# Two gated attention layers with routed experts over eight sequences

A Trainium2 kernel in raw Bass, and a series of changes to it. Each change is traced through the code, then its result is given.

The kernel runs two attention layers over eight sequences of 128 tokens, each followed by routed expert blocks, with operands split into high and low parts. The tensor engine writes many results into the two PSUM banks of `MB`, used in the order of `RING`: `take` checks that order and waits for the reader of the use two places earlier, and `done` counts the use in `full`. The second layer's score tiles rotate through `SP`, `TP` and `OC`, counted by `slot_full`. The vector engine takes maxima, shifts queries and normalises, the scalar engine applies exponentials and makes high parts, GPSIMD does bias and statistics work, and the sync engine moves heads through DRAM. Semaphores order all five engines.

## The inputs

The reference program's inputs, by name, type and shape:

~~~text
x: float32 [8, 128, 128]
ctx_1024: float32 [8, 128, 128]
mask_BxS2_bf0: bool [8, 128]
g_xattn: float32 [2]
g_ffn: float32 [2]
L0_xattn_Wq: float32 [128, 1024]
L0_xattn_Wk: float32 [128, 1024]
L0_xattn_Wv: float32 [128, 1024]
L0_xattn_Wo: float32 [1024, 128]
L0_xattn_bo: float32 [128]
L0_ffn_gate_w: float32 [12, 128]
L0_ffn_expert_bias: float32 [12]
L0_ffn_w1: float32 [8, 256, 128]
L0_ffn_w2: float32 [8, 128, 256]
L1_xattn_Wq: float32 [128, 128]
L1_xattn_bq: float32 [128]
L1_xattn_Wk: float32 [128, 128]
L1_xattn_bk: float32 [128]
L1_xattn_Wv: float32 [128, 128]
L1_xattn_bv: float32 [128]
L1_xattn_Wo: float32 [128, 128]
L1_xattn_bo: float32 [128]
L1_ffn_router_w: float32 [128, 8]
L1_ffn_router_b: float32 [8]
L1_ffn_routed_w1: float32 [8, 128, 64]
L1_ffn_routed_w3: float32 [8, 128, 64]
L1_ffn_routed_w2: float32 [8, 64, 128]
L1_ffn_shared_w1: float32 [2, 128, 64]
L1_ffn_shared_w3: float32 [2, 128, 64]
L1_ffn_shared_w2: float32 [2, 64, 128]
~~~

## The kernel

This version passes the check below. Parts that the changes do not touch are left out, as marked.

~~~python
import math
from contextlib import ExitStack
import numpy as np
import concourse.bass as bass
from concourse import mybir
F32 = mybir.dt.float32
F32R = mybir.dt.float32r
BF16 = mybir.dt.bfloat16
U8 = mybir.dt.uint8
ALU = mybir.AluOpType
ACT = mybir.ActivationFunctionType
X = mybir.AxisListType.X
P = 128
B = 8
T = B * P
HALF = T // 2
HB = B // 2
H4 = 4
G = 4
DH0 = 64
SCALE0 = DH0 ** -0.5
DH1 = 8
# ... lines 23 to 27 left out
STEPS = 2 * G
UNITS = 2 * STEPS
N0 = 2 * E0F
N1 = 2 * C1
MASKED = -float(2 ** 100)
EPS = 1e-5
def pair1(n):
    return (n % C1 - 1) % C1
def ring_order():
    uses = [("k", 0, 0), ("k", 0, 1), ("t", 0, 0), ("v", 0, 0), ("q", 0, 0), ("q", 0, 1), ("v", 0, 1)]
    for u in range(UNITS):
        s = u // 2 + 1
        if s < STEPS:
            uses += ([("k", s, 0), ("q", s, 0), ("k", s, 1)] if u % 2 == 0 else
                     [("q", s, 1), ("v", s, 0), ("v", s, 1)])
        uses += {4: [("t", 0, 1)], 12: [("t", 1, 0)], 13: [("l", 0, 0)], 14: [("k1", 0), ("k1", 1)],
                 15: [("v1", 0), ("v1", 1)]}.get(u, [])
        uses += {8: [("y0", 0, 0)], 9: [("y0", 0, 1)]}.get(u, [])
    for n in range(N0):
        uses += {0: [("y0", 1, 0)], 1: [("y0", 1, 1)], 5: [("t", 1, 1)], 6: [("l", 0, 1)], 10: [("t", 2, 0)],
                 11: [("q1", 0)]}.get(n, [])
    for b in range(B):
        uses.append(("m", b))
        uses += {0: [("t", 2, 1)], 6: [("y1", 0, 0), ("y1", 0, 1)]}.get(b, [])
        uses.append(("o", b - 2) if b > 1 else ("w", b))
        uses += [("q1", 1)] if b == 0 else []
    uses += [("o", B - 2), ("t", 3, 0), ("o", B - 1), ("l", 1, 0)]
    uses += [("y1", 1, 0), ("y1", 1, 1), ("g", 0), ("t", 3, 1)]
    for n in range(1, N1):
        if pair1(n) < C1 - 1:
            uses.append(("b", n))
        uses += {2: [("l", 1, 1)], 4: [("g", 1)]}.get(n, [])
    return uses
RING = ring_order()
USE = {name: k for k, name in enumerate(RING)}
AREAS = [("s", 0, 0), ("s", 0, 1)]
# ... lines 64 to 66 left out
AREA = {name: k for k, name in enumerate(AREAS)}
def build(nc, x, ctxT, mask, g_x, g_f, w0, wo0, bo0, gw0, gb0, f0w1, f0w2,
          wqk1, bqk1, wv1, bv1, wo1, bo1, gw1, gb1, f1w13, f1w2,
          ident, causal, k_rows, zeros, col_sel, pairs, rev0, rev1, out):
    with ExitStack() as ctx:
        def sb(name, shape, dt=F32):
            return ctx.enter_context(nc.sbuf_tensor(name, shape, dt))
        def sem(name):
            return ctx.enter_context(nc.semaphore(name))
# ... lines 76 to 115 left out
        v0 = arena_f[:, 4 * T:6 * T].rearrange("p (s b n) -> p s b n", s=2, b=HB)
        v1pad = arena_f[:, 0:4 * T].rearrange("p (b i n) -> p b i n", b=B, i=4)
        S_sb = sb("S_sb", [P, 2, H4, P])
        PT = sb("PT", [P, 2, H4, P])
        nmax = sb("nmax", [P, 2, H4])
        sumT = sb("sumT", [P, 4, 32])
        rsumT = sb("rsumT", [P, 2, 4])
        R = sb("R", [P, 2 * P])
        oT = sb("oT", [P, 8, HALF])
        PT1 = [flat.rearrange("p (j i q) -> p j i q", j=4, i=4) for flat in (
            oT[:, 0:4, :].rearrange("p a t -> p (a t)"), oT[:, 4:8, :].rearrange("p a t -> p (a t)"), arena_f[:, 4 * T:6 * T])]
        wo_sb = sb("wo_sb", [P, 8, P])
        w1_raw = sb("w1_raw", [P, 256])
        w1_hi = sb("w1_hi", [P, 256], F32R)
        w1_lo = sb("w1_lo", [P, 256], F32R)
        wv1_sb = sb("wv1_sb", [P, P])
        wo1_sb = sb("wo1_sb", [P, P])
        bqk = sb("bqk", [P, 2])
        q1_hi = sb("q1_hi", [P, HALF], F32R)
        q1_lo = sb("q1_lo", [P, HALF], F32R)
        v1f = sb("v1f", [P, B, P])
        NM = sb("NM", [P, P])
# ... lines 138 to 157 left out
        row_dram = nc.dram_tensor("row_dram", (2, P, T), F32, kind="Internal").ap()
        k_dram = nc.dram_tensor("k_dram", (16, 24, T), F32, kind="Internal").ap()
        q_dram = nc.dram_tensor("q_dram", (2, 16, 24, HALF), F32, kind="Internal").ap()
        SP, TP, OC, MB = (ctx.enter_context(nc.psum_tensor(n, [P, 2, 512], F32)) for n in ("SP", "TP", "OC", "MB"))
        SLOT = [SP, TP, OC]
        def half(h):
            return slice(HALF * h, HALF * (h + 1))
        def seqs(h):
            return slice(HB * h, HB * (h + 1))
        def batch(b):
            return slice(P * b, P * (b + 1))
        def by_seq(ap):
            return ap.rearrange("p (b k) -> p b k", b=HB)
        def nth(n, h):
            return 2 * n + h + 1
        def area(*name):
            return AREA[name] % 3, AREA[name] // 3
# ... lines 175 to 191 left out
        stat, rstds, normed_, hi_, lo_, flat_, biased, res = (
            sem(n) for n in ("stat", "rstd", "xn", "xhi", "xlo", "xflat", "biased", "res"))
        diff, ediff, gated = ([sem(f"{n}{i}") for i in range(2)] for n in ("diff", "ediff", "gated"))
        h_full, hid_done, y_full, added = (sem(n) for n in ("h_full", "hid_done", "y_full", "added"))
        k1_his, k1_los, v1_done, v1_clear, v1_pad, k_moved = (
            sem(n) for n in ("k1_his", "k1_los", "v1_done", "v1_clear", "v1_pad", "k_moved"))
        warm_set = sem("warm_set")
        row_made, row_sent, row_moved = sem("row_made"), sem("row_sent"), sem("row_moved")
        k_sent, q_sent = sem("k_sent"), [sem("q_sent0"), sem("q_sent1")]
        q1_his, q1_los = sem("q1_his"), sem("q1_los")
        q_moved = [sem(f"q_moved{i}") for i in range(4)]
        slot_full = [sem(f"slot_full{i}") for i in range(3)]
        maxed1, shifted1, expd1, o_sum1, o_done1 = (
            sem(n) for n in ("maxed1", "shifted1", "expd1", "o_sum1", "o_done1"))
        gate_hi, gate_lo, pairs_done, in_pairs = sem("gate_hi"), sem("gate_lo"), sem("pairs_done"), sem("in_pairs")
        h1_full, silu1, up1, y1_full = (sem(n) for n in ("h1_full", "silu1", "up1", "y1_full"))
        fin, stored = sem("fin"), sem("stored")
        order = {e: [sem(f"{e}_order"), 0] for e in ("dve", "pool")}
        def link(eng, name, ins):
            c = order[name]
            c[1] += 1
            ins.then_inc(c[0], 1)
            eng.wait_ge(c[0], c[1])
        def ring(name):
            return MB[:, USE[name] % 2, :]
        def wait_full(eng, name):
            eng.wait_ge(full[USE[name] % 2], USE[name] // 2 + 1)
        def ring_read(kind, a, b=0):
            return {"k": (k_ready, 2 * a + b + 1), "q": (q_ready, 2 * a + b + 1), "v": (v_ready, 2 * a + b + 1),
                    "t": (flat_, nth(a // 2, b)) if a % 2 else (lo_, nth(a, b)), "l": (logit_in, nth(a, b)),
                    "y0": (res, 2 * a + b + 1), "y1": (res, 4 + 2 * a + b + 1),
                    "k1": (k1_los, a + 1), "v1": (v1_done, a + 1), "q1": (q1_los, a + 1),
                    "m": (shifted1, a + 1), "o": (o_done1, a + 1), "g": (gate_lo, a + 1),
                    "b": (up1, 2 * a + 2)}[kind]
        def area_read(kind, b, j):
            return (maxed1 if kind == "s" else expd1), 2 * b + j + 1
        block = ctx.enter_context(nc.Block())
        @block.sync
        def _(sp):
            def spread(dst, src, n, s):
                sp.dma_start(dst, src.rearrange("(a t) -> a t", a=1).to_broadcast([P, n])).then_inc(s, 16)
            xt = x.rearrange("b t d -> t b d")
            sp.dma_start(x_sb[:, seqs(0), :], xt[:, seqs(0), :]).then_inc(in_x[0], 16)
# ... lines 235 to 238 left out
            sp.dma_start(x_sb[:, seqs(1), :], xt[:, seqs(1), :]).then_inc(in_x[1], 16)
            sp.dma_start(ctx_f[:, half(1)], ctxT[:, half(1)]).then_inc(in_ctx[1], 16)
            sp.dma_start(w0_raw[:, 1], w0[1]).then_inc(in_w0[1], 16)
            sp.dma_start(k_rows_sb[:], k_rows).then_inc(in_rows, 16)
# ... lines 243 to 246 left out
            for g in range(2, G):
                sp.wait_ge(*((w_first, 2) if g == 2 else (w_lo, 2)))
                sp.dma_start(w0_raw[:, g % 2], w0[g]).then_inc(in_w0[g % 2], 16)
            sp.dma_start(wo_sb[:], wo0.rearrange("c p n -> p c n")).then_inc(in_wo, 16)
# ... lines 251 to 260 left out
            spread(bv1_sb[:], bv1, P, in_wv1)
            sp.dma_start(wo1_sb[:], wo1).then_inc(in_wv1, 16)
            spread(col_sel_sb[:].rearrange("p i n -> p (i n)"), col_sel, 4 * P, in_wv1)
            sp.dma_start(gw_sb[1][:], gw1).then_inc(in_r1, 16)
            spread(gb_sb[1][:], gb1, E1, in_r1)
            spread(rev_sb[1][:], rev1, E1, in_r1)
            def send_heads(dram, c, src, sent):
                sp.dma_start(dram[:, DH1 * c:DH1 * (c + 1), :], src.bitcast(F32)).then_inc(sent, 16)
            def place_heads(dst, dram, tok, moved):
                for j in range(4):
                    sp.dma_start(dst[32 * j:32 * j + 24, :, tok].bitcast(F32),
                                 dram.rearrange("(j i) r t -> j r i t", j=4)[j]).then_inc(moved, 16)
            sp.wait_ge(row_made, 2)
            for n in range(2):
                sp.dma_start(row_dram[n], f1_r[:, n, 0:T].bitcast(F32)).then_inc(row_sent, 16)
            sp.wait_ge(row_sent, 32)
            wait_full(sp, ("v", STEPS - 1, 1))
            for n, dst in enumerate((k1s, q1s)):
                for j in range(4):
                    sp.dma_start(dst[32 * j + 24:32 * j + 32].bitcast(F32),
                                 row_dram[n].rearrange("(j i r) t -> j r i t", j=4, i=4)[j]).then_inc(row_moved, 16)
            sp.wait_ge(scores, UNITS)
            spread(v1pad.rearrange("p b i n -> p (b i n)"), zeros, 4 * T, v1_clear)
            sp.wait_ge(k1_los, 2)
            for c, src in enumerate((k1_hi, k1_lo, k1_hi)):
                send_heads(k_dram, c, src, k_sent)
            sp.wait_ge(k_sent, 48)
            place_heads(k1s, k_dram, slice(0, T), k_moved)
            sp.wait_ge(f0_los, 4)
            sp.dma_start(ew_raw[:, 0:2 * P * C1].rearrange("p (e n) -> p e n", e=C1), f1w13.rearrange("e p n -> p e n")
                         ).then_inc(in_f1, 16)
            sp.wait_ge(v1_done, 2)
            sp.dma_start(pair_raw, pairs).then_inc(in_pairs, 16)
            sp.dma_start(f1_w2[:], f1w2.rearrange("e p n -> p e n")).then_inc(in_f1w2, 16)
            for h in range(2):
                sp.wait_ge(q1_his, h + 1)
                send_heads(q_dram[h], 0, q1_hi[:], q_sent[h])
                send_heads(q_dram[h], 1, q1_hi[:], q_sent[h])
                sp.wait_ge(q1_los, h + 1)
                send_heads(q_dram[h], 2, q1_lo[:], q_sent[h])
                sp.wait_ge(q_sent[h], 48)
                for w in range(2):
                    tok = slice(2 * P * w, 2 * P * (w + 1))
                    place_heads(q1s[:, :, half(h)][:, :, tok], q_dram[h][:, :, tok], slice(0, 2 * P), q_moved[2 * h + w])
            ot = out.rearrange("b t d -> t b d")
            for k in range(4):
                sp.wait_ge(fin, k + 1)
                sp.dma_start(ot[:, 2 * k:2 * k + 2, :], xn[:, 2 * k:2 * k + 2, :]).then_inc(stored, 16)
            sp.wait_ge(stored, 64)
        @block.gpsimd
        def _(pool):
            g = nc.gpsimd
            def const(dst, value):
                g.memset(dst, value).then_inc(consts, 1)
            def rstd_of(n, h):
                pool.wait_ge(stat, nth(n, h))
                if n == h == 0:
                    pool.wait_ge(consts, 1)
                link(pool, "pool", g.tensor_scalar(var_eps[:, seqs(h)], mv[:, seqs(h), 1], EPS, None, ALU.add))
                g.tensor_tensor(rstd[:, seqs(h)], var_eps[:, seqs(h)], neg_half[:, seqs(h)], ALU.pow
                                ).then_inc(rstds, 1)
# ... lines 322 to 326 left out
            def split_f0(piece):
                sl = slice(512 * piece, 512 * (piece + 1))
                pool.wait_ge(f0_his, piece + 1)
                g.tensor_tensor(f0_lo[:, sl], ew_raw[:, sl], f0_hi[:, sl].bitcast(F32), ALU.subtract
                                ).then_inc(f0_los, 1)
            def split_f1(piece):
                sl = slice(320 * piece, 320 * (piece + 1))
                pool.wait_ge(f1_his, piece + 1)
                g.tensor_tensor(f1_lo[:, sl], ew_raw[:, sl], f1_hi[:, sl].bitcast(F32), ALU.subtract
                                ).then_inc(f1_los, 1)
            def add_bias(n, h):
                pool.wait_ge(normed_, HB * nth(n, h))
                pool.wait_ge(bog_done, 2)
                g.tensor_tensor(x_sb[:, seqs(h), :], x_sb[:, seqs(h), :],
                                bog[:, n // 2].unsqueeze(1).to_broadcast([P, HB, P]), ALU.add).then_inc(biased, 1)
            def shift(u, b):
                pool.wait_ge(maxed, 2 * u + b + 1)
                g.tensor_tensor(S_sb[:, b], S_sb[:, b], nmax[:, b].unsqueeze(2).to_broadcast([P, H4, P]), ALU.add
                                ).then_inc(shifted, 1)
            def best_difference(n, h):
                pool.wait_ge(diff[n], h + 1)
                g.tensor_tensor(rs[:, 3, :], euler[:], rs[:, 2, :], ALU.pow).then_inc(ediff[n], 1)
            g.memset(warm_sb[:], 0.0).then_inc(warm_set, 1)
            const(neg_half[:], -0.5)
            g.memset(k1_lo.bitcast(F32), 0.0).then_inc(row_made, 1)
            rstd_of(0, 0)
            const(euler[:], math.e)
# ... lines 354 to 365 left out
            for u in range(UNITS):
                shift(u, 0)
                shift(u, 1)
                for hook in hooks.get(u, ()):
                    hook()
            rstd_of(1, 1)
            best_difference(0, 1)
            rstd_of(2, 0)
            add_bias(2, 0)
            rstd_of(2, 1)
            hooks = {0: [lambda: add_bias(2, 1)], 2: [lambda: split_f1(0), lambda: split_f1(1)],
                     3: [lambda: split_f1(2), lambda: split_f1(3)], 7: [lambda: rstd_of(3, 0)]}
            for b in range(B):
                for hook in hooks.get(b, ()):
                    hook()
            best_difference(1, 0)
            rstd_of(3, 1)
            best_difference(1, 1)
        @block.scalar
        def _(act):
            sc = nc.scalar
            def split_ctx(h):
                act.wait_ge(in_ctx[h], 16)
                sc.activation(ctxT_hi[:, half(h)], ctx_f[:, half(h)], ACT.Copy).then_inc(ctx_hi, 1)
            def split_w0(gr, part):
                sl = slice(0, 512) if part == 0 else slice(512, 768)
                act.wait_ge(in_w0[gr % 2], 16 * (gr // 2 + 1))
                sc.activation(w0_hi[:, gr, sl], w0_raw[:, gr % 2, sl], ACT.Copy).then_inc(w_hi, 1)
            def split_f0(piece):
                sl = slice(512 * piece, 512 * (piece + 1))
                act.wait_ge(in_f0, 16)
                sc.activation(f0_hi[:, sl], ew_raw[:, sl], ACT.Copy).then_inc(f0_his, 1)
            def split_f1(piece):
                sl = slice(320 * piece, 320 * (piece + 1))
                act.wait_ge(in_f1, 16)
                if piece == 0:
                    act.wait_ge(k_sent, 48)
                sc.activation(f1_hi[:, sl], ew_raw[:, sl], ACT.Copy).then_inc(f1_his, 1)
            def split_w1(j):
                sl = slice(P * j, P * (j + 1))
                act.wait_ge(in_w1, 32)
                sc.activation(w1_hi[:, sl], w1_raw[:, sl], ACT.Copy, scale=SCALE1 if j == 0 else 1.0
                              ).then_inc(w1_his, 1)
            def xnT_hi_copy(n, h):
                name = ("t", n, h)
                wait_full(act, name)
                sc.activation(xnT_hi[:, half(h)], ring(name), ACT.Copy).then_inc(hi_, 1)
            def queries0(s, p):
                name = ("q", s, p)
# ... lines 415 to 434 left out
            def exp0(u, b):
                act.wait_ge(turned, 2 * u + b + 1)
                if u:
                    act.wait_ge(o_full, u)
                sc.activation(PT[:, b], TP[:, b, :].rearrange("p (h q) -> p h q", h=H4), ACT.Exp).then_inc(expd, 1)
            def keys1(h):
                name = ("k1", h)
                wait_full(act, name)
                act.wait_ge(bqk_done, 1)
                act.wait_ge(row_sent, 32)
                sc.activation(k1_hi[:, half(h)], ring(name), ACT.Identity, bias=bqk[:, 1:2]).then_inc(k1_his, 1)
            def key_rows():
                act.wait_ge(in_rows, 16)
                act.wait_ge(row_made, 1)
                sc.activation(k1_hi, k1_lo.bitcast(F32), ACT.Identity, bias=k_rows_sb[:, 0:1]).then_inc(row_made, 1)
            def queries1(h):
                name = ("q1", h)
                wait_full(act, name)
                if h:
                    act.wait_ge(q_sent[0], 48)
                sc.activation(q1_hi[:], ring(name), ACT.Identity, bias=bqk[:, 0:1]).then_inc(q1_his, 1)
            def values1(h, i):
                act.wait_ge(v1_done, h + 1)
# ... lines 458 to 461 left out
            def silu0(n, c):
                act.wait_ge(h_full, 2 * n + c + 1)
                if n > 1:
                    act.wait_ge(y_full, n - 1)
                bank = (SP, TP)[n % 2]
                sc.activation(hid[:, n % 2, c, :], bank[:, c, :], ACT.Silu).then_inc(hid_done, 1)
            def exp1(b, j):
                slot, k = area("t", b, j)
                act.wait_ge(slot_full[slot], k + 1)
                if b > 2:
                    wait_full(act, ("o", b - 3))
                elif b == j == 0:
                    act.wait_ge(full[USE["y0", 1, 1] % 2], USE["y0", 1, 1] // 2 + 1)
                ins = sc.activation(PT1[b % 3][:, 2 * j:2 * j + 2], SLOT[slot][:].rearrange("p j (i q) -> p j i q", i=4),
                                    ACT.Exp)
                ins.then_inc(expd1, 1)
            def silu_1(n):
                act.wait_ge(h1_full, n + 1)
                if n > 1:
                    act.wait_ge(up1, 2 * (n - 1))
                bank = (OC, SP)[n % 2]
                sc.activation(hid[:, n % 2, 0, :], bank[:, 0, :], ACT.Silu).then_inc(silu1, 1)
            def gates_hi(h):
                name = ("g", h)
                wait_full(act, name)
                if h:
                    act.wait_ge(up1, 2 * C1)
                else:
                    act.wait_ge(q_sent[1], 48)
                sc.activation(gateT_hi, ring(name)[0:E1, :], ACT.Copy).then_inc(gate_hi, 1)
            def pair_rows():
                act.wait_ge(in_pairs, 16)
                sc.activation(pair_sel, pair_raw, ACT.Copy).then_inc(pairs_done, 1)
            act.dma_start(ctx_f[:, half(0)], ctxT[:, half(0)]).then_inc(in_ctx[0], 16)
            split_w0(0, 0)
            split_ctx(0)
# ... lines 498 to 508 left out
            act.wait_ge(in_misc, 64)
            sc.activation(tanh_g[:], gates_in[:], ACT.Tanh).then_inc(tanh_done, 1)
            hooks = {0: [lambda: split_w0(2, 0), lambda: split_w0(2, 1)], 2: [lambda: split_w0(3, 0), lambda: split_w0(3, 1)],
                     4: [lambda: xnT_hi_copy(0, 1)], 5: [key_rows],
# ... lines 513 to 533 left out
            for n in range(N0):
                silu0(n, 0)
                silu0(n, 1)
                for hook in hooks.get(n, ()):
                    hook()
            hooks = {0: [lambda: xnT_hi_copy(2, 1)], 1: [lambda: queries1(1)],
                     2: [lambda: split_f1(0), lambda: split_f1(1)], 3: [lambda: split_f1(2), lambda: split_f1(3)],
                     4: [pair_rows]}
            for b in range(B):
                for hook in hooks.get(b, ()):
                    hook()
                exp1(b, 0)
                exp1(b, 1)
            xnT_hi_copy(3, 0)
            hooks = {1: [lambda: gates_hi(0), lambda: xnT_hi_copy(3, 1)], 5: [lambda: gates_hi(1)]}
            for n in range(N1):
                silu_1(n)
                for hook in hooks.get(n, ()):
                    hook()
        @block.vector
        def _(dve):
            v = nc.vector
            def statistics(n, h):
# ... lines 557 to 563 left out
                ins.then_inc(stat, 1)
            def normed(n, h):
                dve.wait_ge(rstds, nth(n, h))
                dve.wait_ge(stat, nth(n, h))
                for b in range(HB * h, HB * (h + 1)):
                    v.scalar_tensor_tensor(xn[:, b, :], x_sb[:, b, :], mv[:, b, 0:1], rstd[:, b:b + 1].to_broadcast([P, P]),
                                           ALU.subtract, ALU.mult).then_inc(normed_, 1)
            def xnT_lo_copy(n, h):
                name = ("t", n, h)
                dve.wait_ge(hi_, nth(n, h))
                ins = v.tensor_tensor(xnT_lo[:, half(h)], ring(name), xnT_hi[:, half(h)].bitcast(F32), ALU.subtract)
                ins.then_inc(lo_, 1)
                if n % 2:
                    v.tensor_copy(xnT[:], ring(name)).then_inc(flat_, 1)
            def split_ctx(h):
                dve.wait_ge(ctx_hi, h + 1)
                v.tensor_tensor(ctxT_lo[:, half(h)], ctx_f[:, half(h)], ctxT_hi[:, half(h)].bitcast(F32), ALU.subtract
                                ).then_inc(ctx_lo, 1)
# ... lines 582 to 591 left out
            def output_bias():
                dve.wait_ge(tanh_done, 1)
                for n in range(2):
                    v.tensor_scalar(bog[:, n], bo_sb[:, n], tanh_g[:, n:n + 1], None, ALU.mult).then_inc(bog_done, 1)
# ... lines 596 to 605 left out
            def tile_max(u, b):
                dve.wait_ge(masked, 2 * u + b + 1)
                if u:
                    dve.wait_ge(shifted, 2 * (u - 1) + b + 1)
                v.tensor_reduce(nmax[:, b], S_sb[:, b], X, ALU.max, negate=True).then_inc(maxed, 1)
            def normalise(u):
                g, w = u // 2 % G, u % 2
# ... lines 613 to 624 left out
                v.tensor_tensor(oT[:, 2 * g:2 * g + 2, 2 * P * w:2 * P * (w + 1)],
                                OC[:, 0, :].rearrange("p (a q) -> p a q", a=2),
                                R[:].unsqueeze(1).to_broadcast([P, 2, 2 * P]), ALU.mult).then_inc(o_done, 1)
            def residual(n, h, w):
                name = ("y0" if n == 0 else "y1", h, w)
                b = HB * h + 2 * w
                wait_full(dve, name)
                dve.wait_ge(biased, nth(n, h))
                ins = v.scalar_tensor_tensor(x_sb[:, b:b + 2, :], ring(name)[:, 0:2 * P].rearrange("p (b d) -> p b d", b=2),
                                             tanh_g[:, n:n + 1], x_sb[:, b:b + 2, :], ALU.mult, ALU.add)
                ins.then_inc(res, 1)
            def stats_after(n, h):
                dve.wait_ge(res, 2 * nth(n // 2, h))
                statistics(n, h)
            def route_best(n, h, parts=(0, 1)):
                ne = E0 if n == 0 else E1
                t_ = lambda k: rt[:, k, :, 0:ne]
                wide = lambda ap: ap.unsqueeze(2).to_broadcast([P, HB, ne])
                over = lambda r: r[:].unsqueeze(1).to_broadcast([P, HB, ne])
                L = logit[:, :, 0:ne]
                def first_best(src, best, onehot):
                    link(dve, "dve", v.tensor_reduce(rs[:, best, :], src, X, ALU.max))
                    link(dve, "dve", v.tensor_tensor(t_(2), src, wide(rs[:, best, :]), ALU.is_equal))
                    link(dve, "dve", v.tensor_tensor(t_(2), t_(2), over(rev_sb[n]), ALU.mult))
                    link(dve, "dve", v.tensor_reduce(rs[:, 7, :], t_(2), X, ALU.max))
                    link(dve, "dve", v.tensor_tensor(t_(onehot), t_(2), wide(rs[:, 7, :]), ALU.is_equal))
                if 0 in parts:
                    name = ("l", n, h)
                    wait_full(dve, name)
                    if h == 0:
                        dve.wait_ge((in_r0, in_r1)[n], 48)
                    v.tensor_tensor(L, ring(name)[:, 0:HB * ne].rearrange("p (b e) -> p b e", e=ne), over(gb_sb[n]), ALU.add
                                    ).then_inc(logit_in, 1)
                    dve.wait_ge(logit_in, nth(n, h))
                    first_best(L, 0, 0)
                if 1 in parts:
                    link(dve, "dve", v.scalar_tensor_tensor(t_(3), t_(0), -3.0e38, L, ALU.mult, ALU.add))
                    first_best(t_(3), 1, 1)
                    v.tensor_tensor(rs[:, 2, :], rs[:, 1, :], rs[:, 0, :], ALU.subtract).then_inc(diff[n], 1)
            def route_gates(n, h):
# ... lines 665 to 676 left out
                if n == 1 and h == 1:
                    wait_full(dve, ("g", 0))
                v.tensor_tensor(dst, t_(4), t_(5), ALU.add).then_inc(gated[n], 1)
                if n == 0:
                    dve.wait_ge(gated[0], h + 1)
# ... lines 682 to 686 left out
            def expert0(n):
                h, e = n // E0F, n % E0F
                dve.wait_ge(y_full, n + 1)
                if n:
                    dve.wait_ge(added, n)
                for t in range(HB):
                    b = HB * h + t
                    ins = v.scalar_tensor_tensor(x_sb[:, b, :], OC[:, n % 2, batch(t)], gate0[:, b, e:e + 1], x_sb[:, b, :],
                                                 ALU.mult, ALU.add)
                ins.then_inc(added, 1)
            def stats_of_sum(h):
                dve.wait_ge(added, E0F * (h + 1))
                statistics(2, h)
            def bias_qk():
                dve.wait_ge(in_w1, 32)
                v.tensor_scalar(bqk[:, 0:1], bqk_raw[:, 0:1], SCALE1, None, ALU.mult)
                v.tensor_copy(bqk[:, 1:2], bqk_raw[:, 1:2]).then_inc(bqk_done, 1)
# ... lines 704 to 708 left out
            def keys1(h):
# ... lines 710 to 713 left out
                ins.then_inc(k1_los, 1)
            def queries1(h):
                name = ("q1", h)
                dve.wait_ge(q1_his, h + 1)
                ins = v.scalar_tensor_tensor(q1_lo[:], ring(name), bqk[:, 0:1], q1_hi[:].bitcast(F32),
                                             ALU.add, ALU.subtract)
                ins.then_inc(q1_los, 1)
# ... lines 721 to 727 left out
            def max1(b, j):
                slot, k = area("s", b, j)
                dve.wait_ge(slot_full[slot], k + 1)
                ins = v.tensor_reduce(NM[:].rearrange("p (j r) -> p j r", r=32)[:, 2 * j:2 * j + 2, 24:28],
                                      SLOT[slot][:].rearrange("p j (i k) -> p j i k", i=4), X, ALU.max, negate=True)
                ins.then_inc(maxed1, 1)
            def shift1(b):
                name = ("m", b)
                wait_full(dve, name)
                if b % 2 == 0:
                    dve.wait_ge(q_moved[b // 2], 64)
                v.tensor_tensor(q1s[:, :, batch(b)], q1s[:, :, batch(b)].bitcast(F32),
                                ring(name)[:, 0:P].unsqueeze(1).to_broadcast([P, 4, P]), ALU.add).then_inc(shifted1, 1)
            def normalise1(b):
                name = ("o", b)
                wait_full(dve, name)
                if b:
                    dve.wait_ge(o_done1, b)
                v.reciprocal(R1[:], ring(name)[:, P:2 * P]).then_inc(o_sum1, 1)
                dve.wait_ge(o_sum1, b + 1)
                ins = v.tensor_tensor(oT1[:, batch(b)], ring(name)[:, 0:P], R1[:], ALU.mult)
                ins.then_inc(o_done1, 1)
            def hidden1(n):
                h, c = n // C1, pair1(n)
                dve.wait_ge(silu1, n + 1)
                if n > 1:
                    dve.wait_ge(y1_full, n - 1)
                bank = (OC, SP)[n % 2]
                ins = v.tensor_tensor(hid[:, n % 2, 1, :], hid[:, n % 2, 0, :], bank[:, 1, :], ALU.mult)
                if c == C1 - 1:
                    ins.then_inc(up1, 2)
                else:
                    ins.then_inc(up1, 1)
                    wait_full(dve, ("b", n))
                    dve.wait_ge(up1, 2 * n + 1)
                    v.tensor_tensor(hid[:, n % 2, 1, :], hid[:, n % 2, 1, :], ring(("b", n)), ALU.mult).then_inc(up1, 1)
            def gates_lo(h):
                dve.wait_ge(gate_hi, h + 1)
                v.tensor_tensor(gateT_lo, ring(("g", h))[0:E1, :], gateT_hi.bitcast(F32), ALU.subtract
                                ).then_inc(gate_lo, 1)
# ... lines 768 to 803 left out
            for n in range(N0):
                expert0(n)
                for hook in hooks.get(n, ()):
                    hook()
            stats_of_sum(1)
            dve.wait_ge(consts, 6)
            max1(0, 0)
            max1(0, 1)
            normed(2, 1)
            early = {1: [lambda: queries1(1)]}
            mid = {0: [lambda: xnT_lo_copy(2, 1)], 6: [lambda: residual(1, 0, 0), lambda: residual(1, 0, 1)]}
            late = {6: [lambda: stats_after(3, 0)], 7: [lambda: normed(3, 0)]}
            for b in range(B):
                shift1(b)
                for hook in early.get(b, ()):
                    hook()
                if b + 1 < B:
                    max1(b + 1, 0)
                    max1(b + 1, 1)
                for hook in mid.get(b, ()):
                    hook()
                if b > 1:
                    normalise1(b - 2)
                for hook in late.get(b, ()):
                    hook()
            normalise1(B - 2)
            xnT_lo_copy(3, 0)
            normalise1(B - 1)
            route_best(1, 0)
            residual(1, 1, 0)
            residual(1, 1, 1)
            stats_after(3, 1)
            route_gates(1, 0)
            hooks = {0: [lambda: normed(3, 1), lambda: gates_lo(0)], 1: [lambda: xnT_lo_copy(3, 1)],
                     2: [lambda: route_best(1, 1)], 3: [lambda: route_gates(1, 1)], 4: [lambda: gates_lo(1)],
                     5: [lambda: finish(0, 0), lambda: finish(0, 1)]}
            for n in range(N1):
# ... lines 841 to 846 left out
        def _(pe):
            mm = nc.tensor.matmul
            taken = [0]
            def take(name):
                k = USE[name]
                assert taken[0] == k, (name, k, taken[0])
                taken[0] += 1
                if k > 1 and RING[k - 2][0] != "w":
                    pe.wait_ge(*ring_read(*RING[k - 2]))
                return MB[:, k % 2, :]
            def done(name, ins):
                ins.then_inc(full[USE[name] % 2], 1)
            def three(out_, w, m, start=True, stop=True):
                mm(out_, w[0], m[0], start=True, stop=False)
                mm(out_, w[0], m[1], start=False, stop=False)
                return mm(out_, w[1], m[0], start=False, stop=True)
            def keep_clock(dst, times):
                for _ in range(times):
                    ins = mm(dst, warm_sb[:, 0:P], warm_sb[:, 0:dst.shape[-1]], start=True, stop=True)
                return ins
            def fill_wait(b):
                name = ("w", b)
                done(name, keep_clock(take(name)[:, 0:256], 16))
            def xn_transposes(n, h):
                name = ("t", n, h)
                bank = take(name)
                pe.wait_ge(normed_, HB * nth(n, h))
                if n == h == 0:
                    pe.wait_ge(in_id, 16)
                for b in range(HB):
                    ins = nc.tensor.transpose(bank[:, batch(b)], xn[:, HB * h + b, :], id_sb[:])
                done(name, ins)
# ... lines 879 to 959 left out
            def logits(n, h):
                name = ("l", n, h)
                bank = take(name)
                ne = E0 if n == 0 else E1
                pe.wait_ge(flat_, nth(n, h))
                pe.wait_ge((in_r0, in_r1)[n], 48)
                for b in range(HB):
                    ins = mm(bank[:, ne * b:ne * (b + 1)], xnT[:, batch(b)], gw_sb[n][:], start=True, stop=True)
                done(name, ins)
            def hidden0(n):
                h, e = n // E0F, n % E0F
                if n == 0:
                    pe.wait_ge(f0_los, 4)
                    pe.wait_ge(masked, 2 * UNITS)
                    pe.wait_ge(lo_, nth(1, 0))
                elif n == 1:
                    pe.wait_ge(expd, 2 * UNITS)
                else:
                    pe.wait_ge(hid_done, 2 * (n - 1))
                if n == E0F:
                    pe.wait_ge(lo_, nth(1, 1))
                for c in range(2):
                    o = slice(2 * P * e + P * c, 2 * P * e + P * (c + 1))
                    three((SP, TP)[n % 2][:, c, :], (f0_hi[:, o], f0_lo[:, o]), (xnT_hi[:, half(h)], xnT_lo[:, half(h)])
                          ).then_inc(h_full, 1)
            def expert0(n):
                e = n % E0F
                pe.wait_ge(hid_done, 2 * (n + 1))
                if n == 0:
                    pe.wait_ge(in_f0w2, 16)
                    pe.wait_ge(o_done, UNITS)
                elif n > 1:
                    pe.wait_ge(added, n - 1)
                for t in range(HB):
                    for c in range(2):
                        ins = mm(OC[:, n % 2, batch(t)], hid[:, n % 2, c, batch(t)], f0_w2[:, e, c, :],
                                 start=(c == 0), stop=(c == 1))
                ins.then_inc(y_full, 1)
# ... lines 998 to 1002 left out
            def values1(h):
# ... lines 1004 to 1008 left out
                done(name, ins)
            def queries1(h):
                name = ("q1", h)
                bank = take(name)
                pe.wait_ge(lo_, nth(2, h))
                done(name, three(bank, (w1_hi[:, 0:P], w1_lo[:, 0:P]), (xnT_hi[:, half(h)], xnT_lo[:, half(h)])))
            def slot_for(kind, b, j):
                slot, k = area(kind, b, j)
                if k:
                    pe.wait_ge(*area_read(*AREAS[AREA[kind, b, j] - 3]))
                elif slot == 2:
                    pe.wait_ge(added, N0)
                else:
                    pe.wait_ge(hid_done, 2 * N0)
                return slot
            def scores1(b, j):
                slot = slot_for("s", b, j)
                pe.wait_ge(k_moved, 64)
                pe.wait_ge(q_moved[b // 2], 64)
                if b == 0:
                    pe.wait_ge(row_moved, 128)
                for i in range(4):
                    for r in range(2):
                        rows = slice(32 * (2 * j + r), 32 * (2 * j + r + 1))
                        ins = mm(SLOT[slot][:, r, batch(i)], q1s[rows, i, batch(b)], k1s[rows, i, batch(b)],
                                 start=True, stop=True)
                ins.then_inc(slot_full[slot], 1)
            def turned1(b, j):
                slot = slot_for("t", b, j)
                pe.wait_ge(shifted1, b + 1)
                for i in range(4):
                    for r in range(2):
                        rows = slice(32 * (2 * j + r), 32 * (2 * j + r + 1))
                        ins = mm(SLOT[slot][:, r, batch(i)], k1s[rows, i, batch(b)], q1s[rows, i, batch(b)],
                                 start=True, stop=True)
                ins.then_inc(slot_full[slot], 1)
            def maxima1(b):
                name = ("m", b)
# ... lines 1047 to 1051 left out
            def outputs1(b):
                bank = take(("o", b))
                pe.wait_ge(expd1, 2 * (b + 1))
                pe.wait_ge(v1_pad, 4 * (b // HB + 1))
                for i in range(4):
                    for j in range(4):
                        rows = slice(32 * j, 32 * (j + 1))
                        mm(bank[rows, 0:P], v1pad[:, b, i, rows], PT1[b % 3][:, j, i, :], start=(i == 0), stop=(i == 3))
                for i in range(4):
                    for j in range(4):
                        rows = slice(32 * j, 32 * (j + 1))
                        ins = mm(bank[rows, P:2 * P], col_sel_sb[:, i, rows], PT1[b % 3][:, j, i, :],
                                 start=(i == 0), stop=(i == 3))
                done(("o", b), ins)
            def output1(h, w):
                name = ("y1", h, w)
                bank = take(name)
                pe.wait_ge(o_done1, HB * h + 2 * w + 2)
                for b in range(2):
                    ins = mm(bank[:, batch(b)], oT1[:, batch(HB * h + 2 * w + b)], wo1_sb[:], start=True, stop=True)
                done(name, ins)
            def hidden1(n):
                h, c = n // C1, pair1(n)
                if n == 0:
                    pe.wait_ge(f1_los, 4)
                    pe.wait_ge(lo_, nth(3, 0))
                    pe.wait_ge(*area_read("t", B - 2, 1))
                elif n == 1:
                    pe.wait_ge(*area_read("t", B - 1, 0))
                elif n > 1:
                    pe.wait_ge(up1, 2 * (n - 1))
                    if n == C1:
                        pe.wait_ge(lo_, nth(3, 1))
                for k in range(2):
                    o = slice(2 * P * c + P * k, 2 * P * c + P * (k + 1))
                    ins = three((OC, SP)[n % 2][:, k, :], (f1_hi[:, o], f1_lo[:, o]), (xnT_hi[:, half(h)], xnT_lo[:, half(h)]))
                ins.then_inc(h1_full, 1)
# ... lines 1089 to 1159 left out
            hooks = {0: [lambda: output0(1, 0)], 1: [lambda: output0(1, 1)], 5: [lambda: xn_transposes(1, 1)],
                     6: [lambda: logits(0, 1)], 10: [lambda: xn_transposes(2, 0)], 11: [lambda: queries1(0)]}
            for n in range(N0):
                for hook in hooks.get(n, ()):
                    hook()
                if n + 1 < N0:
                    hidden0(n + 1)
                expert0(n)
            hooks = {0: [lambda: xn_transposes(2, 1)],
                     6: [lambda: output1(0, 0), lambda: output1(0, 1)]}
            scores1(0, 0)
            scores1(0, 1)
            scores1(1, 0)
            for b in range(B):
                maxima1(b)
                if b + 1 < B:
                    if b:
                        scores1(b + 1, 0)
                    scores1(b + 1, 1)
                for hook in hooks.get(b, ()):
                    hook()
                if b > 1:
                    outputs1(b - 2)
                else:
                    fill_wait(b)
                turned1(b, 0)
                turned1(b, 1)
                if b == 0:
                    queries1(1)
            outputs1(B - 2)
            xn_transposes(3, 0)
            outputs1(B - 1)
            logits(1, 0)
            hidden1(0)
            hidden1(1)
            output1(1, 0)
            output1(1, 1)
            gates_turn(0)
            expert1(0)
            xn_transposes(3, 1)
            for n in range(1, N1):
                if pair1(n) < C1 - 1:
# ... lines 1202 to 1209 left out
def kernel(**inp):
# ... lines 1211 to 1244 left out
    args = {k: nc.dram_tensor(f"in_{k}", v.shape, mybir.dt.from_np(v.dtype), kind="ExternalInput").ap()
            for k, v in arrays.items()}
    out = nc.dram_tensor("out_x", (B, P, P), F32, kind="ExternalOutput").ap()
# ... lines 1248 to 1251 left out
~~~

## The check

Each version is built for the chip and then run in the instruction-level simulator with its race detector on. The run must end, and the outputs must be finite and agree with the reference within bounds. A version can fail by a data race (a PSUM bank conflict among them), a semaphore race, a deadlock, NaN or inf, wrong values, a read of memory that it has not written, or a refusal by the build. The simulator fills memory that was never written with NaN and refuses most reads of bytes that still belong to an earlier tile.

## Change 1, to the kernel above

~~~diff
--- before.py
+++ after.py
@@ -46,12 +46,13 @@
     for n in range(N0):
         uses += {0: [("y0", 1, 0)], 1: [("y0", 1, 1)], 5: [("t", 1, 1)], 6: [("l", 0, 1)], 10: [("t", 2, 0)],
                  11: [("q1", 0)]}.get(n, [])
-    for b in range(B):
-        uses.append(("m", b))
-        uses += {0: [("t", 2, 1)], 6: [("y1", 0, 0), ("y1", 0, 1)]}.get(b, [])
-        uses.append(("o", b - 2) if b > 1 else ("w", b))
-        uses += [("q1", 1)] if b == 0 else []
-    uses += [("o", B - 2), ("t", 3, 0), ("o", B - 1), ("l", 1, 0)]
+    for b in range(B + 1):
+        if b < B:
+            uses.append(("m", b))
+        uses += {0: [("t", 2, 1), ("w", 0), ("q1", 1)], 5: [("y1", 0, 0), ("y1", 0, 1)], 7: [("t", 3, 0)],
+                 B: [("l", 1, 0)]}.get(b, [])
+        if b:
+            uses.append(("o", b - 1))
     uses += [("y1", 1, 0), ("y1", 1, 1), ("g", 0), ("t", 3, 1)]
     for n in range(1, N1):
         if pair1(n) < C1 - 1:
@@ -122,8 +123,7 @@
         rsumT = sb("rsumT", [P, 2, 4])
         R = sb("R", [P, 2 * P])
         oT = sb("oT", [P, 8, HALF])
-        PT1 = [flat.rearrange("p (j i q) -> p j i q", j=4, i=4) for flat in (
-            oT[:, 0:4, :].rearrange("p a t -> p (a t)"), oT[:, 4:8, :].rearrange("p a t -> p (a t)"), arena_f[:, 4 * T:6 * T])]
+        PT1 = oT[:].rearrange("p a t -> p (a t)").rearrange("p (s j i q) -> p s j i q", s=2, j=4, i=4)
         wo_sb = sb("wo_sb", [P, 8, P])
         w1_raw = sb("w1_raw", [P, 256])
         w1_hi = sb("w1_hi", [P, 256], F32R)
@@ -374,7 +374,7 @@
             add_bias(2, 0)
             rstd_of(2, 1)
             hooks = {0: [lambda: add_bias(2, 1)], 2: [lambda: split_f1(0), lambda: split_f1(1)],
-                     3: [lambda: split_f1(2), lambda: split_f1(3)], 7: [lambda: rstd_of(3, 0)]}
+                     3: [lambda: split_f1(2), lambda: split_f1(3)], 5: [lambda: rstd_of(3, 0)]}
             for b in range(B):
                 for hook in hooks.get(b, ()):
                     hook()
@@ -468,11 +468,11 @@
             def exp1(b, j):
                 slot, k = area("t", b, j)
                 act.wait_ge(slot_full[slot], k + 1)
-                if b > 2:
-                    wait_full(act, ("o", b - 3))
+                if b > 1:
+                    act.wait_ge(full[USE["o", b - 2] % 2], USE["o", b - 2] // 2 + 1)
                 elif b == j == 0:
                     act.wait_ge(full[USE["y0", 1, 1] % 2], USE["y0", 1, 1] // 2 + 1)
-                ins = sc.activation(PT1[b % 3][:, 2 * j:2 * j + 2], SLOT[slot][:].rearrange("p j (i q) -> p j i q", i=4),
+                ins = sc.activation(PT1[:, b % 2, 2 * j:2 * j + 2], SLOT[slot][:].rearrange("p j (i q) -> p j i q", i=4),
                                     ACT.Exp)
                 ins.then_inc(expd1, 1)
             def silu_1(n):
@@ -538,13 +538,12 @@
                     hook()
             hooks = {0: [lambda: xnT_hi_copy(2, 1)], 1: [lambda: queries1(1)],
                      2: [lambda: split_f1(0), lambda: split_f1(1)], 3: [lambda: split_f1(2), lambda: split_f1(3)],
-                     4: [pair_rows]}
+                     4: [pair_rows], 7: [lambda: xnT_hi_copy(3, 0)]}
             for b in range(B):
                 for hook in hooks.get(b, ()):
                     hook()
                 exp1(b, 0)
                 exp1(b, 1)
-            xnT_hi_copy(3, 0)
             hooks = {1: [lambda: gates_hi(0), lambda: xnT_hi_copy(3, 1)], 5: [lambda: gates_hi(1)]}
             for n in range(N1):
                 silu_1(n)
@@ -810,9 +809,9 @@
             max1(0, 0)
             max1(0, 1)
             normed(2, 1)
-            early = {1: [lambda: queries1(1)]}
-            mid = {0: [lambda: xnT_lo_copy(2, 1)], 6: [lambda: residual(1, 0, 0), lambda: residual(1, 0, 1)]}
-            late = {6: [lambda: stats_after(3, 0)], 7: [lambda: normed(3, 0)]}
+            early = {1: [lambda: queries1(1)], 7: [lambda: xnT_lo_copy(3, 0)]}
+            mid = {0: [lambda: xnT_lo_copy(2, 1)], 5: [lambda: residual(1, 0, 0), lambda: residual(1, 0, 1)]}
+            late = {5: [lambda: stats_after(3, 0)], 6: [lambda: normed(3, 0)]}
             for b in range(B):
                 shift1(b)
                 for hook in early.get(b, ()):
@@ -822,14 +821,12 @@
                     max1(b + 1, 1)
                 for hook in mid.get(b, ()):
                     hook()
-                if b > 1:
-                    normalise1(b - 2)
+                if b:
+                    normalise1(b - 1)
                 for hook in late.get(b, ()):
                     hook()
-            normalise1(B - 2)
-            xnT_lo_copy(3, 0)
+            route_best(1, 0)
             normalise1(B - 1)
-            route_best(1, 0)
             residual(1, 1, 0)
             residual(1, 1, 1)
             stats_after(3, 1)
@@ -1056,11 +1053,11 @@
                 for i in range(4):
                     for j in range(4):
                         rows = slice(32 * j, 32 * (j + 1))
-                        mm(bank[rows, 0:P], v1pad[:, b, i, rows], PT1[b % 3][:, j, i, :], start=(i == 0), stop=(i == 3))
+                        mm(bank[rows, 0:P], v1pad[:, b, i, rows], PT1[:, b % 2, j, i, :], start=(i == 0), stop=(i == 3))
                 for i in range(4):
                     for j in range(4):
                         rows = slice(32 * j, 32 * (j + 1))
-                        ins = mm(bank[rows, P:2 * P], col_sel_sb[:, i, rows], PT1[b % 3][:, j, i, :],
+                        ins = mm(bank[rows, P:2 * P], col_sel_sb[:, i, rows], PT1[:, b % 2, j, i, :],
                                  start=(i == 0), stop=(i == 3))
                 done(("o", b), ins)
             def output1(h, w):
@@ -1166,7 +1163,7 @@
                     hidden0(n + 1)
                 expert0(n)
             hooks = {0: [lambda: xn_transposes(2, 1)],
-                     6: [lambda: output1(0, 0), lambda: output1(0, 1)]}
+                     5: [lambda: output1(0, 0), lambda: output1(0, 1)], 7: [lambda: xn_transposes(3, 0)]}
             scores1(0, 0)
             scores1(0, 1)
             scores1(1, 0)
@@ -1178,19 +1175,17 @@
                     scores1(b + 1, 1)
                 for hook in hooks.get(b, ()):
                     hook()
-                if b > 1:
-                    outputs1(b - 2)
+                turned1(b, 0)
+                if b:
+                    outputs1(b - 1)
                 else:
                     fill_wait(b)
-                turned1(b, 0)
                 turned1(b, 1)
                 if b == 0:
                     queries1(1)
-            outputs1(B - 2)
-            xn_transposes(3, 0)
-            outputs1(B - 1)
             logits(1, 0)
             hidden1(0)
+            outputs1(B - 1)
             hidden1(1)
             output1(1, 0)
             output1(1, 1)
~~~

The change issues `outputs1(b - 1)` between the two `turned1` calls, cuts `PT1` to two slots in `oT`, and reorders `ring_order` and the hooks around the final normalisation. Two things are to be checked: whether `exp1` overwrites a `PT1` slot only after `outputs1(b - 2)` has read it, and whether the new `RING` order matches every `take` and leaves the engines' waits free of a cycle.

`PT1` views the 4096 elements per partition of `oT` as two slots of 2048, indexed `b % 2`. From batch 2, `exp1` waits for the `full` count of `("o", b - 2)`. `outputs1(b - 2)` gives it on its last matmul, and the Trainium skill's "TensorE: Matmul & The Clock Gate" states that matmuls complete in program order. Batches 0 and 1 follow the `("y0", 1, 1)` wait of `exp1(0, 0)`. No slot is overwritten early.

The calls of trip 0 take `m`, `t`, `w`, `q1`; later trips take `("m", b)` and `("o", b - 1)`, with the `y1` pair in trip 5, `("t", 3, 0)` in trip 7 and `("l", 1, 0)` before `("o", 7)`, as listed. `outputs1(b - 1)` needs `expd1` at `2 * b`, and both `turned1` calls behind that count are in trip `b - 1`.

In trip 5, `normalise1(3)` has supplied `o_done1` 4, and `residual(1, 0, 0)` frees the bank for `outputs1(4)`. `normed(3, 0)` and `normalise1(5)`, in vector trip 6, precede the transposes of trip 7; `xnT_lo_copy(3, 0)` feeds `logits(1, 0)`, and `normalise1(6)` feeds `outputs1(7)`. `exp1(b - 1, j)` itself waits for no use later than `("o", b - 3)`, taken in trip `b - 2`, so each of these waits points backwards.

Verdict: it passes the check.

Result: the version passed the check.

## Change 2, to the kernel above

~~~diff
--- before.py
+++ after.py
@@ -48,9 +48,9 @@
                  11: [("q1", 0)]}.get(n, [])
     for b in range(B):
         uses.append(("m", b))
-        uses += {0: [("t", 2, 1)], 6: [("y1", 0, 0), ("y1", 0, 1)]}.get(b, [])
-        uses.append(("o", b - 2) if b > 1 else ("w", b))
-        uses += [("q1", 1)] if b == 0 else []
+        uses += {0: [("t", 2, 1), ("q1", 1)], 6: [("y1", 0, 0), ("y1", 0, 1)]}.get(b, [])
+        if b > 1:
+            uses.append(("o", b - 2))
     uses += [("o", B - 2), ("t", 3, 0), ("o", B - 1), ("l", 1, 0)]
     uses += [("y1", 1, 0), ("y1", 1, 1), ("g", 0), ("t", 3, 1)]
     for n in range(1, N1):
@@ -199,7 +199,7 @@
         row_made, row_sent, row_moved = sem("row_made"), sem("row_sent"), sem("row_moved")
         k_sent, q_sent = sem("k_sent"), [sem("q_sent0"), sem("q_sent1")]
         q1_his, q1_los = sem("q1_his"), sem("q1_los")
-        q_moved = [sem(f"q_moved{i}") for i in range(4)]
+        q_moved = [sem("q_moved0"), sem("q_moved1")]
         slot_full = [sem(f"slot_full{i}") for i in range(3)]
         maxed1, shifted1, expd1, o_sum1, o_done1 = (
             sem(n) for n in ("maxed1", "shifted1", "expd1", "o_sum1", "o_done1"))
@@ -301,7 +301,7 @@
                 sp.wait_ge(q_sent[h], 48)
                 for w in range(2):
                     tok = slice(2 * P * w, 2 * P * (w + 1))
-                    place_heads(q1s[:, :, half(h)][:, :, tok], q_dram[h][:, :, tok], slice(0, 2 * P), q_moved[2 * h + w])
+                    place_heads(q1s[:, :, half(h)][:, :, tok], q_dram[h][:, :, tok], slice(0, 2 * P), q_moved[h])
             ot = out.rearrange("b t d -> t b d")
             for k in range(4):
                 sp.wait_ge(fin, k + 1)
@@ -735,7 +735,7 @@
                 name = ("m", b)
                 wait_full(dve, name)
                 if b % 2 == 0:
-                    dve.wait_ge(q_moved[b // 2], 64)
+                    dve.wait_ge(q_moved[b // HB], 64 * (b % HB // 2 + 1))
                 v.tensor_tensor(q1s[:, :, batch(b)], q1s[:, :, batch(b)].bitcast(F32),
                                 ring(name)[:, 0:P].unsqueeze(1).to_broadcast([P, 4, P]), ALU.add).then_inc(shifted1, 1)
             def normalise1(b):
@@ -851,7 +851,7 @@
                 k = USE[name]
                 assert taken[0] == k, (name, k, taken[0])
                 taken[0] += 1
-                if k > 1 and RING[k - 2][0] != "w":
+                if k > 1:
                     pe.wait_ge(*ring_read(*RING[k - 2]))
                 return MB[:, k % 2, :]
             def done(name, ins):
@@ -862,11 +862,7 @@
                 return mm(out_, w[1], m[0], start=False, stop=True)
             def keep_clock(dst, times):
                 for _ in range(times):
-                    ins = mm(dst, warm_sb[:, 0:P], warm_sb[:, 0:dst.shape[-1]], start=True, stop=True)
-                return ins
-            def fill_wait(b):
-                name = ("w", b)
-                done(name, keep_clock(take(name)[:, 0:256], 16))
+                    mm(dst, warm_sb[:, 0:P], warm_sb[:, 0:dst.shape[-1]], start=True, stop=True)
             def xn_transposes(n, h):
                 name = ("t", n, h)
                 bank = take(name)
@@ -1024,7 +1020,7 @@
             def scores1(b, j):
                 slot = slot_for("s", b, j)
                 pe.wait_ge(k_moved, 64)
-                pe.wait_ge(q_moved[b // 2], 64)
+                pe.wait_ge(q_moved[b // HB], 64 * (b % HB // 2 + 1))
                 if b == 0:
                     pe.wait_ge(row_moved, 128)
                 for i in range(4):
@@ -1181,7 +1177,7 @@
                 if b > 1:
                     outputs1(b - 2)
                 else:
-                    fill_wait(b)
+                    keep_clock(ring(("m", b))[:, 256:512], 16)
                 turned1(b, 0)
                 turned1(b, 1)
                 if b == 0:
~~~

The change drops the `"w"` ring entries, sends the filler matmuls to columns 256:512 of the `("m", b)` bank, and replaces four `q_moved` semaphores with two counted to 64 and 128. Two things are to be checked: whether `q_moved[h]` reaches 64 only after all four copies of the first `w` have landed, and whether `keep_clock` leaves intact what `shift1` reads.

For each `h`, the sync engine calls `place_heads` twice, for `w` 0 and 1, with no wait between them. Eight copies of 16 now count on `q_moved[h]`, 128 in all. `scores1(0, 0)` waits for `q_moved[0]` at 64 and reads batch 0, which, of these eight copies, only the first four write. The Trainium skill's "DMA: Bandwidth & Descriptors" gives a rule by which a 24-row copy uses 12 engines, and says that the sequencer adds the other 4 at once and that two transfers sharing a semaphore can fill each other's count. With eight copies in flight, 32 of the increments wait for no data, and the missing 32 can come partly from the second `w`. A count of 64 therefore does not prove that the first four copies have landed, and the matmuls can read stale `q1s`.

`keep_clock` is a second fault. It writes columns 256:512 of the bank whose columns 0:128 `shift1(b)` reads, with no wait on `shifted1` at `b + 1` ahead of it. The tensor engine issues `scores1(0, 0)` before the loop that holds `keep_clock`, so the ambiguous wait is met first.

Verdict: it fails with a semaphore race.

Result: the version failed with a semaphore race.

~~~text
SemaphoreRace: PE (I-3316) waits for semaphore $183 q_moved0 >= 64, which can be met by SP (I-119) (incremented it to 16), SP (I-120) (incremented it to 32), SP (I-121) (incremented it to 48), SP (I-122) (incremented it to 64) and also by SP (I-123) (incremented it to 80), SP (I-124) (incremented it to 96), SP (I-125) (incremented it to 112), SP (I-126) (incremented it to 128): on hardware the wait may pass after either.
~~~

## Change 3, on top of change 1

~~~diff
--- before.py
+++ after.py
@@ -49,7 +49,7 @@
     for b in range(B + 1):
         if b < B:
             uses.append(("m", b))
-        uses += {0: [("t", 2, 1), ("w", 0), ("q1", 1)], 5: [("y1", 0, 0), ("y1", 0, 1)], 7: [("t", 3, 0)],
+        uses += {0: [("t", 2, 1)], 1: [("q1", 1)], 5: [("y1", 0, 0), ("y1", 0, 1)], 7: [("t", 3, 0)],
                  B: [("l", 1, 0)]}.get(b, [])
         if b:
             uses.append(("o", b - 1))
@@ -199,7 +199,7 @@
         row_made, row_sent, row_moved = sem("row_made"), sem("row_sent"), sem("row_moved")
         k_sent, q_sent = sem("k_sent"), [sem("q_sent0"), sem("q_sent1")]
         q1_his, q1_los = sem("q1_his"), sem("q1_los")
-        q_moved = [sem(f"q_moved{i}") for i in range(4)]
+        q_moved = [sem("q_moved0"), sem("q_moved1")]
         slot_full = [sem(f"slot_full{i}") for i in range(3)]
         maxed1, shifted1, expd1, o_sum1, o_done1 = (
             sem(n) for n in ("maxed1", "shifted1", "expd1", "o_sum1", "o_done1"))
@@ -264,8 +264,10 @@
             sp.dma_start(gw_sb[1][:], gw1).then_inc(in_r1, 16)
             spread(gb_sb[1][:], gb1, E1, in_r1)
             spread(rev_sb[1][:], rev1, E1, in_r1)
-            def send_heads(dram, c, src, sent):
-                sp.dma_start(dram[:, DH1 * c:DH1 * (c + 1), :], src.bitcast(F32)).then_inc(sent, 16)
+            def split_heads(dram, hi, lo, parts, sent):
+                for c in range(3):
+                    sp.dma_start(dram[:, DH1 * c:DH1 * (c + 1), :], (hi, lo)[parts[c]].bitcast(F32)).then_inc(sent, 16)
+                sp.wait_ge(sent, 48)
             def place_heads(dst, dram, tok, moved):
                 for j in range(4):
                     sp.dma_start(dst[32 * j:32 * j + 24, :, tok].bitcast(F32),
@@ -282,9 +284,7 @@
             sp.wait_ge(scores, UNITS)
             spread(v1pad.rearrange("p b i n -> p (b i n)"), zeros, 4 * T, v1_clear)
             sp.wait_ge(k1_los, 2)
-            for c, src in enumerate((k1_hi, k1_lo, k1_hi)):
-                send_heads(k_dram, c, src, k_sent)
-            sp.wait_ge(k_sent, 48)
+            split_heads(k_dram, k1_hi, k1_lo, (0, 1, 0), k_sent)
             place_heads(k1s, k_dram, slice(0, T), k_moved)
             sp.wait_ge(f0_los, 4)
             sp.dma_start(ew_raw[:, 0:2 * P * C1].rearrange("p (e n) -> p e n", e=C1), f1w13.rearrange("e p n -> p e n")
@@ -293,15 +293,9 @@
             sp.dma_start(pair_raw, pairs).then_inc(in_pairs, 16)
             sp.dma_start(f1_w2[:], f1w2.rearrange("e p n -> p e n")).then_inc(in_f1w2, 16)
             for h in range(2):
-                sp.wait_ge(q1_his, h + 1)
-                send_heads(q_dram[h], 0, q1_hi[:], q_sent[h])
-                send_heads(q_dram[h], 1, q1_hi[:], q_sent[h])
                 sp.wait_ge(q1_los, h + 1)
-                send_heads(q_dram[h], 2, q1_lo[:], q_sent[h])
-                sp.wait_ge(q_sent[h], 48)
-                for w in range(2):
-                    tok = slice(2 * P * w, 2 * P * (w + 1))
-                    place_heads(q1s[:, :, half(h)][:, :, tok], q_dram[h][:, :, tok], slice(0, 2 * P), q_moved[2 * h + w])
+                split_heads(q_dram[h], q1_hi[:], q1_lo[:], (0, 0, 1), q_sent[h])
+                place_heads(q1s, q_dram[h], half(h), q_moved[h])
             ot = out.rearrange("b t d -> t b d")
             for k in range(4):
                 sp.wait_ge(fin, k + 1)
@@ -733,8 +727,8 @@
             def shift1(b):
                 name = ("m", b)
                 wait_full(dve, name)
-                if b % 2 == 0:
-                    dve.wait_ge(q_moved[b // 2], 64)
+                if b % HB == 0:
+                    dve.wait_ge(q_moved[b // HB], 64)
                 v.tensor_tensor(q1s[:, :, batch(b)], q1s[:, :, batch(b)].bitcast(F32),
                                 ring(name)[:, 0:P].unsqueeze(1).to_broadcast([P, 4, P]), ALU.add).then_inc(shifted1, 1)
             def normalise1(b):
@@ -1021,7 +1015,7 @@
             def scores1(b, j):
                 slot = slot_for("s", b, j)
                 pe.wait_ge(k_moved, 64)
-                pe.wait_ge(q_moved[b // 2], 64)
+                pe.wait_ge(q_moved[b // HB], 64)
                 if b == 0:
                     pe.wait_ge(row_moved, 128)
                 for i in range(4):
@@ -1162,7 +1156,7 @@
                 if n + 1 < N0:
                     hidden0(n + 1)
                 expert0(n)
-            hooks = {0: [lambda: xn_transposes(2, 1)],
+            hooks = {0: [lambda: xn_transposes(2, 1)], 1: [lambda: queries1(1)],
                      5: [lambda: output1(0, 0), lambda: output1(0, 1)], 7: [lambda: xn_transposes(3, 0)]}
             scores1(0, 0)
             scores1(0, 1)
@@ -1175,14 +1169,10 @@
                     scores1(b + 1, 1)
                 for hook in hooks.get(b, ()):
                     hook()
-                turned1(b, 0)
                 if b:
                     outputs1(b - 1)
-                else:
-                    fill_wait(b)
+                turned1(b, 0)
                 turned1(b, 1)
-                if b == 0:
-                    queries1(1)
             logits(1, 0)
             hidden1(0)
             outputs1(B - 1)
~~~

The change moves each query half with one `place_heads` and one `q_moved` semaphore, drops the filler use, and puts `queries1(1)` at batch 1 and `outputs1(b - 1)` ahead of `turned1(b, 0)`. Two things are to be checked: whether the new `RING` order and waits leave no cycle around `queries1(1)`, and whether the `q1_los` and `q_moved` waits cover every access to `q1_hi`, `q1_lo` and `q1s`.

The ring now runs `m0`, `t(2,1)`, `m1`, `q1(1)`, `o0`, `m2`, matching the calls of trips 0 to 2. `queries1(1)` takes the bank of `("t", 2, 1)` and needs `lo_` 6, from `xnT_lo_copy(2, 1)` in vector trip 0. Its scalar reader follows `exp1(0, 1)`, whose `turned1(0, 1)` is in trip 0. Its vector reader follows `shift1(1)`, whose `maxima1(1)` is issued earlier. `maxima1(2)` then gets `q1_los` 2, and `scores1(4, 0)` in trip 3 is the first call to need `q_moved[1]`. `outputs1(b - 1)` needs `expd1` at `2 * b`, from `turned1` calls of trip `b - 1`, so standing ahead of `turned1(b, 0)` closes no circle.

The vector engine raises `q1_los` after waiting on `q1_his`, so the sends follow both writes. `split_heads` waits for 3 × 16 = 48. The scalar `queries1(1)` waits for `q_sent[0]` 48 before rewriting `q1_hi`, and the vector rewrite of `q1_lo` follows through `q1_his` 2. Each `q_moved[h]` counts only four copies, 64 in total; `scores1` awaits its half's count in every batch, `shift1` at batches 0 and 4, and `turned1` awaits `shifted1`.

Verdict: it passes the check.

Result: the version passed the check.
